# A change to a kernel

A Trainium2 kernel in raw Bass. Each change is traced through the code before it is run; then its result is given, and at the end why.

## The inputs

The reference program's inputs, by name, type and shape:

~~~text
x: float32 [64, 256, 256]
ctx_768: float32 [64, 120, 192]
L0_xattn_Wq: float32 [256, 256]
L0_xattn_Wk: float32 [192, 256]
L0_xattn_Wv: float32 [192, 256]
L0_xattn_Wo: float32 [256, 256]
L0_xattn_bo: float32 [256]
L0_ffn_ln1_g: float32 [256]
L0_ffn_ln1_b: float32 [256]
L0_ffn_w1: float32 [1024, 256]
L0_ffn_b1: float32 [1024]
L0_ffn_ln2_g: float32 [1024]
L0_ffn_ln2_b: float32 [1024]
L0_ffn_w2: float32 [256, 1024]
L0_ffn_b2: float32 [256]
~~~

## The kernel

This version passes the check below. Parts that the changes do not touch are left out, as marked.

~~~python
from contextlib import ExitStack
import numpy as np
import concourse.bass as bass
from concourse import mybir
P = 128
ALU = mybir.AluOpType
ACT = mybir.ActivationFunctionType
AX = mybir.AxisListType
F32 = mybir.dt.float32
F16 = mybir.dt.float16
BF16 = mybir.dt.bfloat16
HEADS = 8
LN_EPS = 1e-5
QMAX = 127.0
CLIP = 1e-5
MAGIC = 12582912.0
HALF_ONE = 1536.0
MAGIC_H = MAGIC + float(0x6600)
def live(b, n):
    return not isinstance(b, int) or 0 <= b < n
def after(eng, sem, count):
    if not (isinstance(count, int) and count <= 0):
        eng.wait_ge(sem, count)
def steps(eng, first, last, skew_first, skew_last, body, unroll=2, aside={}):
    skew_last -= (skew_last - skew_first) % unroll
    for i in range(first, skew_first):
        body(i, i % unroll)
        if i in aside:
            aside[i]()
    with eng.Fori(skew_first, skew_last - unroll + 1, unroll) as i:
        for n in range(unroll):
            body(i + n, n)
    for i in range(skew_last, last):
        body(i, i % unroll)
        if i in aside:
            aside[i]()
def xattn_ffn(nc, KV, x, x_t, ctx_t_in, wq, wk, wv, wo, bo, ln1_g, ln1_b, w1, b1, ln2_g, ln2_b, w2, b2, out):
    NB, ROWS, D = x.shape
    KP = ctx_t_in.shape[3]
    F = w1.shape[2]
    T = ROWS // P
    C = D // P
    FC = F // P
    HD = D // HEADS
    HC = HEADS // C
    HALF = P // 2
# ... lines 47 to 52 stand in the diff
        def sb(name, shape, dt=F32, scope=ctx):
            return scope.enter_context(nc.sbuf_tensor(name, shape, dt))
        def sem(name):
            return ctx.enter_context(nc.semaphore(name))
        banks = ctx.enter_context(nc.psum_tensor("banks", [P, 8, 512], F32))
        bank = [banks[:, n, :] for n in range(4)]
        pair_a = banks[:, 4:6, :]
        pair_b = banks[:, 6:8, :]
        ident_h = sb("ident_h", [P, P], F16)
# ... lines 62 to 72 left out
        neg_half = sb("neg_half", [P, 2 * T])
        w1_t = sb("w1_t", [P, C, F], BF16)
        w2_t = sb("w2_t", [P, FC, D], BF16)
# ... lines 76 to 85 left out
        h_dq = sb("h_dq", [P, NB, T])
# ... lines 87 to 95 left out
        bias_load = sem("bias_load")
# ... lines 97 to 110 left out
        w_out_done = sem("w_out_done")
# ... lines 112 to 141 left out
        on_done = sem("on_done")
        y_ps = sem("y_ps")
        xr_done = sem("xr_done")
        x1_done = sem("x1_done")
# ... lines 146 to 198 left out
        w2_sum = sb("w2_sum", [P, D], BF16)
        neg_one = sb("neg_one", [P, P], F16)
# ... lines 201 to 211 stand in the diff
        h_res2 = sb("h_res2", [P, NB, T])
        table = sb("table", [P, 1])
        gains_loaded = sem("gains_loaded")
        w2_summed = sem("w2_summed")
# ... lines 216 to 222 left out
        u_ps = sem("u_ps")
        gelu_done = sem("gelu_done")
        gnm_done = sem("gnm_done")
        ssq_done = sem("ssq_done")
        gve_done = sem("gve_done")
        gr_done = sem("gr_done")
        g_centred = sem("g_centred")
# ... lines 230 to 237 stand in the diff
        gt_done = sem("gt_done")
        y2_ps = sem("y2_ps")
        out_done = sem("out_done")
        stored = [sem(f"stored{r}") for r in range(4)]
        last_max = sem("last_max")
        last_inv = sem("last_inv")
        last_qs = sem("last_qs")
        last_quant = sem("last_quant")
        last_y = sem("last_y")
# ... lines 247 to 260 left out
        b1_part = sb("b1_part", [P, 3, F // P], BF16, scope=early_mem)
        wq_sb = sb("wq_sb", [P, C, D], scope=early_mem)
        r_diag = sb("r_diag", [P, P, T], scope=early_mem)
        early_mem.close()
        ffn_mem = ctx.enter_context(ExitStack())
# ... lines 266 to 273 stand in the diff
        k_t = sb("k_t", [P, 2, C, KP], scope=late_mem)
        v_sb = sb("v_sb", [KV, 4, D], scope=late_mem)
# ... lines 276 to 298 stand in the diff
        FFN_L0, FFN_L1, FFN_END = 8, NB - 3, NB + 3
        N_CONST = 7
# ... lines 301 to 304 left out
        with nc.Block() as block:
            @block.sync
            def _(sp):
                def load_rows():
                    for dst, src in ((g1_bc, ln1_g), (b1n_bc, ln1_b), (b2_bc, b2)):
                        sp.dma_start(dst[:, :], src.rearrange("(a n) -> a n", a=1).to_broadcast([P, D])).then_inc(rows_load, 16)
# ... lines 311 to 347 left out
                def attn(i, n):
# ... lines 349 to 368 left out
                    if live(b, NB):
                        after(sp, x1_stored[r], (b - r) * 4)
                        sp.dma_start(xr[:, r, :, :], x[b].rearrange("(t p) n -> p t n", p=P)).then_inc(xr_loaded[r], 16)
                    b, r = i - 4, n
                    if live(b, NB):
                        sp.wait_ge(b2_done, b + 1)
                        sp.dma_start(out[b].rearrange("(t p) n -> p t n", p=P), xr[:, r, :, :]).then_inc(x1_stored[r], 16)
# ... lines 376 to 380 left out
                steps(sp, A0, NB + 5, L0, L1, attn, 4, aside)
# ... lines 382 to 387 stand in the diff
                for n, b in enumerate((NB - 2, NB - 1)):
                    for t in range(T):
                        store_last(b, t, n * T + t + 1)
                sp.wait_ge(last_stored, 16 * 2 * T)
            @block.gpsimd
            def _(pool):
# ... lines 394 to 398 left out
                for m, value in ((neg_half, -0.5), (eps_t, LN_EPS), (inv_d3, 1.0 / D ** 3),
                                 (var_mul, (1.0 + LN_EPS) / D), (var_add, LN_EPS * LN_EPS)):
                    pool.memset(m[:, :], value).then_inc(s_const, 1)
                pool.memset(head_map[:, :, :, :], 0.0).then_inc(s_map, 1)
# ... lines 403 to 409 stand in the diff
                    m, part = n // 2, n % 2
                    raw = (w1_raw, w2_raw)[m][:, :, :].rearrange("p a n -> p (a n)")[:, part * C * F // 2:(part + 1) * C * F // 2]
                    return m, raw
                def round_weight(n):
# ... lines 414 to 416 left out
                    pool.tensor_scalar(raw, raw, w_inv[:, m:m + 1], MAGIC, ALU.mult, ALU.add).then_inc(w_rounded, 1)
# ... lines 418 to 458 left out
                def quantise(b, r):
                    q = r % 2
                    pool.wait_ge(h_scaled, b + 1)
                    pool.tensor_copy(h_dq[:, b, :], h_cl[:, q, :])
                    for t in range(T):
                        last = pool.tensor_scalar(h[:, r, t, :], h[:, r, t, :], h_qs[:, q, t:t + 1], MAGIC,
                                                  ALU.mult, ALU.add)
                    last.then_inc(hq_done, 1)
# ... lines 467 to 505 left out
                def store(b, r):
                    pool.wait_ge(out_done, b * T + T)
                    pool.dma_start(out[b].rearrange("(t p) n -> p t n", p=P), res[:, r, :, :],
                                   accum_op=ALU.add).then_inc(stored[r], 16)
# ... lines 510 to 540 stand in the diff
                    pool.tensor_tensor(f_r[:, m % 2, :], f_ve[:, m % 2, :], neg_half[:, 0:T], ALU.pow).then_inc(f_r_done, 1)
# ... lines 542 to 574 stand in the diff
                store(NB - 4, 0)
                store(NB - 3, 1)
                for r in range(4):
                    pool.wait_ge(stored[r], NB * 4 if r < 2 else NB * 4 - 16)
            @block.vector
            def _(dve):
                dve.memset(ones[:, :], 1.0).then_inc(s_const, 1)
                dve.memset(neg_one[:, :], -HALF_ONE).then_inc(s_const, 1)
# ... lines 583 to 661 left out
                def attn(i, n):
# ... lines 663 to 704 left out
                    if live(b, NB):
# ... lines 706 to 711 left out
                        dve.tensor_tensor(q_t[:, p, :, :].rearrange("p m (t n) -> p m t n", t=T),
                                          q_p.rearrange("p m (t n) -> p m t n", t=T),
                                          r_bc[:, p, :].rearrange("p (n t) -> p t n", t=T).unsqueeze(1).to_broadcast([P, C, T, P]),
                                          ALU.mult).then_inc(q_done, 1)
# ... lines 716 to 754 stand in the diff
                    for t in range(T):
                        last = dve.bn_stats(f_st[:, p, t, :], xr[:, r, t, :])
                    last.then_inc(x1_stats, 1)
                    dve.wait_ge(x1_stats, b - NB + 3)
                    for t in range(T):
                        last = dve.bn_aggr(f_mv[:, p, t, :], f_st[:, p, t, :])
                    last.then_inc(x1_aggr, 1)
                    dve.wait_ge(x1_aggr, b - NB + 3)
                    dve.tensor_scalar(f_ve[:, p, :], f_mv[:, p, :, 1], 1.0 + LN_EPS, LN_EPS * LN_EPS,
                                      ALU.mult, ALU.add).then_inc(last_ve, 1)
# ... lines 765 to 772 left out
                def affine_h(b, r, between=None):
# ... lines 774 to 788 left out
                    dve.tensor_scalar(h_cl[:, p, :], h_max[:, p, :], CLIP, 1.0 / QMAX,
                                      ALU.max, ALU.mult).then_inc(h_clipped, 1)
                    dve.wait_ge(h_clipped, b + 1)
                    dve.reciprocal(h_qs[:, p, :], h_cl[:, p, :]).then_inc(h_scaled, 1)
# ... lines 793 to 797 left out
                statistics(NB - 2, 2)
# ... lines 799 to 837 stand in the diff
                dve.wait_ge(b2_done, NB)
                dve.wait_ge(stored[2], (NB - 4) * 4)
# ... lines 840 to 850 stand in the diff
                act.dma_start(wq_sb[:, :, :], wq.rearrange("(c p) n -> p c n", p=P)).then_inc(wq_load, 16)
# ... lines 852 to 855 left out
                def place_weight(n):
                    m, part = n // 2, n % 2
# ... lines 858 to 878 left out
                def cast_rows(b, r):
                    act.wait_ge(hq_done, b + 1)
                    after(act, turned[r], (b - r) * 4)
                    act.activation(hq[:, r, :, :], h[:, r, :, :], ACT.Copy, bias=-MAGIC).then_inc(hq_cast, 1)
# ... lines 883 to 916 left out
                def attn(i, n):
# ... lines 918 to 928 left out
                    if live(b, NB):
                        after(act, r_chain, 2 * b - 3)
                        act.wait_ge(x_loaded[p], (b - p) * 8 + 16)
                        for t in range(T):
                            act.activation(x_sq[:, p, t, :], x_in[:, p, t, :], ACT.Copy,
                                           accum_out=x_sum[:, p, t:t + 1]).then_inc(x_summed, 1)
                        for t in range(T):
                            act.wait_ge(x_summed, b * T + t + 1)
                            act.activation(x_sq[:, p, t, :], x_in[:, p, t, :], ACT.Square, scale=-float(D),
                                           bias=x_sum[:, p, t:t + 1], accum_out=x_dev[:, p, t:t + 1]).then_inc(x_ssq, 1)
                    if isinstance(i, int) and i == NB - 1:
                        bias_turned(0, 0)
                    if live(i, NB) and not (isinstance(i, int) and i == 0):
# ... lines 942 to 1008 stand in the diff
                aside[NB - 2] = copy_weight_sum
                steps(act, A0, NB, L0, L1, attn, 4, aside)
                logarithms(NB - 1)
# ... lines 1012 to 1043 stand in the diff
                def strip(j):
                    return slice(32 * j, 32 * j + 32)
                pe.wait_ge(s_const, N_CONST)
                pe.wait_ge(wq_load, 16)
                for c in range(C):
                    last = pe.matmul(bank[1][:, 0:D], ones[:, :], wq_sb[:, c, :], start=(c == 0), stop=(c == C - 1))
                last.then_inc(wq_sum, 1)
# ... lines 1051 to 1063 left out
                def sum_weights():
# ... lines 1065 to 1068 left out
                    for f in range(FC):
                        last = pe.matmul(w2s_p, ident_b[:, :], w2_t[:, f, :], start=(f == 0), stop=(f == FC - 1))
                    last.then_inc(w2s_ps, 1)
                aside = {-2: row_maps, 0: last_loads, W_STEP + 12: sum_magnitudes}
                def rows_up(b, n):
                    pe.wait_ge(bt_done, b + 2 - n % 2)
# ... lines 1075 to 1093 stand in the diff
                        for c in range(C):
                            pe.matmul(u_p[t][:, cols], h_t[:, 0, t * C + c, :], w1_t[:, c, cols],
                                      start=(c == 0), stop=False, skip_group_check=True)
                    for m in range(F // 512):
                        cols = slice(m * 512, (m + 1) * 512)
                        last = pe.matmul(u_p[t][:, cols], bias_st[32 * t:32 * t + NBIAS, 0, :],
                                         bias_mov[32 * t:32 * t + NBIAS, cols], start=False, stop=True, skip_group_check=True)
                    last.then_inc(u_ps, 1)
                def turn_bias(b):
# ... lines 1103 to 1145 stand in the diff
                    pe.wait_ge(k_done, b + 1)
                    for c in range(C):
                        for j in range(HC):
                            last = pe.matmul(sc_p[:, j, c, :], k_t[strip(j), p, c, :], q_t[strip(j), p, c, :],
                                             start=(c == 0), stop=False, skip_group_check=True)
                    last.then_inc(raw_ps, 1)
                def turn_first_minima():
                    pe.wait_ge(max_done, 1)
                    pe.transpose(nmt_first_p, nm_part[:, :, :].rearrange("p j n -> p (j n)"), ident_h[:, :]).then_inc(nmt_ps, 1)
# ... lines 1155 to 1232 left out
                def attn(i, n):
# ... lines 1234 to 1272 left out
                    if isinstance(i, int) and i == NB - 1:
                        pe.wait_ge(bias_load, 16 * HC)
# ... lines 1275 to 1281 left out
                values(NB - 1, 3)
                first_rows_up(1)
# ... lines 1284 to 1292 stand in the diff
                for r in range(4):
# ... lines 1294 to 1316 stand in the diff
def laid_out(inputs):
# ... lines 1318 to 1342 left out
~~~

## The check

Each version is built for the chip and then run in the instruction-level simulator with its race detector on. The run must end, and the outputs must be finite and agree with the reference within bounds. A version can fail by a data race, a semaphore race, a deadlock, NaN or inf, wrong values, a read of memory that it has not written, or a refusal by the build. The simulator fills memory that was never written with NaN and refuses most reads of bytes that still belong to an earlier tile. The race detector takes semaphore waits and drains, with what follows from them, as order. Queue order serves between TensorE's matmuls and transposes, except in the row-tile case below; on another engine it does not order a compute instruction's write after an earlier compute instruction's read, whatever the distance. It also counts as data races, when nothing orders them, two engines on one PSUM bank and 32-partition quadrant, reads included; two matmuls from different row tiles of one tiling mode into one bank and quadrant; and two Pool instructions in which different Q7 cores both read or both write the same 16 partitions, the cores being counted from each operand's start partition. A wait on an engine's compute instruction covers its earlier compute instructions. Most reads of SBUF or PSUM bytes last written under another tensor's name are refused, padding included.

## Change 1, to the kernel above

~~~diff
--- before.py
+++ after.py
@@ -47,6 +47,7 @@
     RB = ROWS // 32
     SCALE = float(HD) ** -0.5
     NBIAS = 6
+    PART = 256
     b1_rows = nc.dram_tensor("b1_rows", [NBIAS, F], BF16, kind="Internal").ap()
     r_rows = nc.dram_tensor("r_rows", [NB, ROWS], F32, kind="Internal").ap()
     with ExitStack() as ctx:
@@ -201,11 +202,12 @@
         g_sum = sb("g_sum", [P, 2, T])
         g_nm = sb("g_nm", [P, 2, T])
         g_ssq = sb("g_ssq", [P, 2, T])
-        g_ve = sb("g_ve", [P, 2, T])
-        g_r = sb("g_r", [P, 2, T])
+        g_vm = sb("g_vm", [P, 2, 2 * T])
+        g_rq = sb("g_rq", [P, 2, 2 * T])
+        powers = sb("powers", [P, 2 * T])
         g_max = sb("g_max", [P, 4, T])
-        g_inv = sb("g_inv", [P, 2, T])
-        g_qs = sb("g_qs", [P, 2, T])
+        last_scale = sb("last_scale", [P, T])
+        last_inverse = sb("last_inverse", [P, T])
         g_dq = sb("g_dq", [P, 4, T])
         h_inv = sb("h_inv", [P, NB, T])
         h_res = sb("h_res", [P, NB, T])
@@ -230,8 +232,12 @@
         g_affine = sem("g_affine")
         g_maxed = sem("g_maxed")
         floor_set = sem("floor_set")
-        g_inverted = sem("g_inverted")
-        gqs_done = sem("gqs_done")
+        gmx_done = sem("gmx_done")
+        powers_set = sem("powers_set")
+        part_centred = sem("part_centred")
+        part_done = sem("part_done")
+        b_placed = sem("b_placed")
+        g_turned = [sem(f"g_turned{p}") for p in range(2)]
         gdq_done = sem("gdq_done")
         gq_done = sem("gq_done")
         gt_ps = sem("gt_ps")
@@ -266,8 +272,9 @@
         g2_bc = sb("g2_bc", [P, F], scope=ffn_mem)
         b2n_bc = sb("b2n_bc", [P, F], scope=ffn_mem)
         bias_st = sb("bias_st", [P, 2, P], BF16, scope=ffn_mem)
-        g = sb("g", [P, 2, T, F], scope=ffn_mem)
         gn_low = sb("gn_low", [P, 2, T, F + 4], scope=ffn_mem)
+        nq = sb("nq", [P, 2, T, F], F16, scope=ffn_mem)
+        part = sb("part", [P, 2, T, PART], scope=ffn_mem)
         late_mem = ExitStack()
         probs = sb("probs", [KV, 2, HC, C, ROWS], scope=late_mem)
         q_t = sb("q_t", [P, 2, C, ROWS], scope=late_mem)
@@ -276,23 +283,20 @@
         log_sum = sb("log_sum", [P, C, ROWS], scope=late_mem)
         inv_sum = sb("inv_sum", [P, C, ROWS], scope=late_mem)
         late_mem.close()
-        res = sb("res", [P, 4, T, D], scope=ffn_mem)
-        g_t = sb("g_t", [P, T, FC, P], F16, scope=ffn_mem)
-        g_t_last = sb("g_t_last", [P, T, FC, P], F16, scope=ffn_mem)
+        res = h
+        g_t = sb("g_t", [P, 4, T, FC, P], F16, scope=ffn_mem)
         g_dev = sb("g_dev", [P, T, F], BF16, scope=ffn_mem)
         gn_high = sb("gn_high", [P, 2, T, F + 4], scope=ffn_mem)
         gn_rows = [gn_low[:, 0, :, :], gn_low[:, 1, :, :], gn_high[:, 0, :, :], gn_high[:, 1, :, :]]
         gn = [a[:, :, 0:F] for a in gn_rows]
         gn_floor = [a[:, :, F:F + 1] for a in gn_rows]
         gn_floored = [a[:, :, 0:F + 1] for a in gn_rows]
-        gn_half = [a.bitcast(F16) for a in gn_rows]
-        gt_p = banks[:, 0:T, :].bitcast(F16).rearrange("p t (f n) -> p t f n", n=P)
-        gt_words = banks[:, 0:T, :]
-        y2_last = [bank[3][:, 0:D], pair_a[:, 0, 0:D]]
-        g_t_last_words = g_t_last[:, :, :, :].rearrange("p t f n -> p t (f n)").bitcast(F32)
-        g_t_words = g_t[:, :, :, :].rearrange("p t f n -> p t (f n)").bitcast(F32)
+        late_gt = {NB - 4: banks[:, 6:8, :], NB - 3: banks[:, 4:6, :], NB - 2: banks[:, 0:2, :], NB - 1: banks[:, 6:8, :]}
+        b2n_p = banks[:, 0:T, :].rearrange("p t n -> p (t n)")
         y2_p = bank[2].rearrange("p (t n) -> p t n", t=T)
         y2_tiles = [y2_p[:, t, :] for t in range(T)]
+        y2_other = [bank[3][:, t * D:(t + 1) * D] for t in range(T)]
+        y2_of = {NB - 4: y2_other, NB - 2: y2_other, NB - 1: [banks[:, 4, 0:D], banks[:, 5, 0:D]]}
         biast_p = bank[3][:, 512 - P:512]
         u_p = [pair_a.rearrange("p a n -> p (a n)"), pair_b.rearrange("p a n -> p (a n)")]
         A0, L0, L1 = -5, 28, NB - 5
@@ -382,6 +386,13 @@
                 for r in range(4):
                     sp.wait_ge(x1_stored[r], NB * 4)
                 sp.wait_ge(bias_load, 16 * HC)
+                def ffn(j, n):
+                    b, p = j - 2, n % 2
+                    after(sp, y2_ps, b - 3)
+                    for t in range(T):
+                        sp.wait_ge(gq_done, b * T + t + 1)
+                        sp.dma_start(g_t[:, b % 4, t, :, :], nq[:, p, t, :], transpose=True).then_inc(g_turned[p], 16)
+                steps(sp, 2, NB - 2, FFN_L0, NB - 6, ffn, 4)
                 def store_last(b, t, count):
                     sp.wait_ge(last_out, count)
                     sp.dma_start(out[b].rearrange("(t p) n -> p t n", p=P)[:, t, :], res[:, b % 4, t, :]).then_inc(last_stored, 16)
@@ -403,7 +414,10 @@
                 pool.wait_ge(s_map, 1)
                 pool.affine_select(out=head_map[:, :, :, :], in_=head_map[:, :, :, :], compare_op=ALU.not_equal, fill=1.0,
                                    base=0, pattern=[[-RB, C], [-32, HC], [-1, RB]], channel_multiplier=1).then_inc(s_map, 1)
+                pool.memset(powers[:, 0:T], -0.5).then_inc(powers_set, 1)
+                pool.memset(powers[:, T:2 * T], -1.0).then_inc(powers_set, 1)
                 pool.wait_ge(s_const, N_CONST)
+                pool.wait_ge(powers_set, 2)
                 def bias_here():
                     pool.wait_ge(s_load, 16 * 2)
                 def weight_part(n):
@@ -510,31 +524,44 @@
                 def out_scale(b, r):
                     pool.tensor_tensor(g_dq[:, r, :], g_max[:, r, :], w_out[:, 0:1].to_broadcast([P, T]),
                                        ALU.mult).then_inc(gdq_done, 1)
-                def quantise_rows(t, r):
+                def quantise_rows(t, r, scale):
                     p = r % 2
-                    pool.tensor_scalar(gn[r][:, t, :], gn[r][:, t, :], g_qs[:, p, t:t + 1], MAGIC_H,
+                    pool.tensor_scalar(nq[:, p, t, :], gn[r][:, t, :], scale, HALF_ONE,
                                        ALU.mult, ALU.add).then_inc(gq_done, 1)
+                def quantise_batch(b, r):
+                    pool.wait_ge(gr_done, b + 3)
+                    if isinstance(b, int) and b == 0:
+                        pool.wait_ge(w_out_done, 1)
+                    if isinstance(b, int) and b == NB - 2:
+                        pool.wait_ge(gt_ps, T)
+                    else:
+                        after(pool, g_turned[r % 2], 16 * (b - r % 2))
+                    out_scale(b, r)
+                    for t in range(T):
+                        quantise_rows(t, r, g_rq[:, r % 2, T + t:T + t + 1])
+                def gain_part(b, t, n):
+                    pool.wait_ge(part_centred, b * T + t + 1)
+                    pool.tensor_tensor(gn[n][:, t, F - PART:F], part[:, n % 2, t, :],
+                                       g2_bc[:, F - PART:F], ALU.mult).then_inc(part_done, 1)
+                def first_scales(b):
+                    pool.wait_ge(gve_done, b + 1)
+                    pool.tensor_tensor(g_rq[:, b % 2, 0:T], g_vm[:, b % 2, 0:T], powers[:, 0:T], ALU.pow).then_inc(gr_done, 1)
+                def scales(b, p):
+                    pool.wait_ge(g_affine, (b - 1) * T)
+                    pool.wait_ge(gve_done, b + 1)
+                    pool.wait_ge(gmx_done, b - 1)
+                    pool.tensor_tensor(g_rq[:, p, :], g_vm[:, p, :], powers[:, :], ALU.pow).then_inc(gr_done, 1)
+                def last_scales():
+                    pool.wait_ge(gmx_done, NB - 1)
+                    pool.tensor_tensor(g_rq[:, 0, T:2 * T], g_vm[:, 0, T:2 * T], powers[:, T:2 * T], ALU.pow).then_inc(gr_done, 1)
                 def ffn(j, n):
-                    p, q = n % 2, 1 - n % 2
-                    r3 = (n + 3) % 4
-                    b = j - 1
-                    if live(b, NB):
-                        if live(j, NB):
-                            pool.wait_ge(g_affine, j * T + T)
-                        pool.wait_ge(gqs_done, b + 1)
-                        if isinstance(j, int) and j == 1:
-                            pool.wait_ge(w_out_done, 1)
-                        out_scale(b, r3)
-                        for t in range(T):
-                            quantise_rows(t, r3)
-                    b = j + 1
-                    if live(b, NB):
-                        after(pool, g_affine, j * T)
-                        pool.wait_ge(gve_done, b + 1)
-                        pool.tensor_tensor(g_r[:, q, :], g_ve[:, q, :], neg_half[:, 0:T], ALU.pow).then_inc(gr_done, 1)
-                    b, r = j - 4, n
-                    if live(b, NB):
-                        store(b, r)
+                    gain_part(j, 0, n)
+                    b = j - 6
+                    if live(b, NB):
+                        store(b, (n + 2) % 4)
+                    gain_part(j, 1, n)
+                    scales(j, n % 2)
+                    quantise_batch(j - 2, (n + 2) % 4)
                 def power(b, m):
                     pool.wait_ge(h_affine, b - 1)
                     pool.wait_ge(last_ve, b - NB + 3)
@@ -542,33 +569,37 @@
                 steps(pool, A0, NB, L0, L1, attn, 4, aside)
                 scale_rows(NB - 3, 1)
                 pool.wait_ge(h_affine, NB - 2)
-                pool.wait_ge(on_done, NB)
                 add_bo(NB - 1, 3)
+                quantise(NB - 3, 1)
                 add_b2(NB - 4, 0)
+                power(NB - 2, 2)
                 pool.wait_ge(h_centred, NB - 1)
                 add_b2(NB - 3, 1)
-                ffn(-1, 3)
-                power(NB - 2, 2)
-                ffn(0, 0)
-                quantise(NB - 3, 1)
+                for t in range(T):
+                    gain_part(0, t, 0)
+                first_scales(0)
+                quantise(NB - 2, 2)
                 add_b2(NB - 2, 2)
-                ffn(1, 1)
+                for t in range(T):
+                    gain_part(1, t, 1)
+                first_scales(1)
                 power(NB - 1, 3)
-                quantise(NB - 2, 2)
                 add_b2(NB - 1, 3)
-                ffn(2, 2)
+                for t in range(T):
+                    gain_part(2, t, 2)
+                scales(2, 0)
                 quantise(NB - 1, 3)
+                quantise_batch(0, 0)
                 for r in range(4):
                     pool.wait_ge(x1_stored[r], NB * 4)
                 ffn(3, 3)
-                steps(pool, 4, NB - 1, FFN_L0, FFN_L1, ffn, 4)
-                pool.wait_ge(g_affine, NB * T)
-                pool.wait_ge(gqs_done, NB - 1)
-                out_scale(NB - 2, 2)
-                for t in range(T):
-                    quantise_rows(t, 2)
+                steps(pool, 4, NB, FFN_L0, FFN_L1, ffn, 4)
+                last_scales()
+                quantise_batch(NB - 2, 2)
+                store(NB - 6, 2)
                 pool.wait_ge(last_qs, 1)
-                quantise_rows(0, 3)
+                pool.wait_ge(gt_ps, 2 * T)
+                quantise_rows(0, 3, last_scale[:, 0:1])
                 store(NB - 5, 3)
                 pool.wait_ge(last_max, T)
                 out_scale(NB - 1, 3)
@@ -716,39 +747,37 @@
                     b = i - 1
                     if live(b, NB):
                         weigh(b, q)
-                def invert_largest(j, n):
+                def centre(j, t, n):
+                    dve.wait_ge(ssq_done, j * T + t + 1)
+                    if t == 0:
+                        after(dve, gq_done, (j - 3) * T)
+                    dve.scalar_tensor_tensor(out=gn[n][:, t, 0:F - PART], in0=u_p[t][:, 0:F - PART], scalar=g_nm[:, n % 2, t:t + 1],
+                                             in1=g2_bc[:, 0:F - PART], op0=ALU.add, op1=ALU.mult).then_inc(g_centred, 1)
+                    if isinstance(j, int) and j < 4 and t == 0:
+                        dve.memset(gn_floor[n], CLIP).then_inc(floor_set, 1)
+                def affine(j, n):
                     p = n % 2
-                    after(dve, gqs_done, j - 1)
-                    dve.wait_ge(g_maxed, j + 1)
-                    dve.reciprocal(g_inv[:, p, :], g_max[:, n, :]).then_inc(g_inverted, 1)
-                def centre(j, n):
-                    p = n % 2
-                    dve.wait_ge(gnm_done, j + 1)
-                    after(dve, gt_ps, (j - 3) * T)
-                    for t in range(T):
-                        dve.scalar_tensor_tensor(out=gn[n][:, t, :], in0=g[:, p, t, :], scalar=g_nm[:, p, t:t + 1],
-                                                 in1=g2_bc[:, :], op0=ALU.add, op1=ALU.mult).then_inc(g_centred, 1)
-                        if t == 0 and not (isinstance(j, int) and j < 5):
-                            invert_largest(j - 1, (n + 3) % 4)
-                    if isinstance(j, int) and j < 4:
-                        dve.memset(gn_floor[n], CLIP).then_inc(floor_set, 1)
-                def ffn(j, n, centred=False):
-                    p = n % 2
-                    if not centred:
-                        centre(j, n)
+                    offset = b2n_bc[:, :] if isinstance(j, int) and j < 4 else b2n_p
+                    if isinstance(j, int) and j == 4:
+                        dve.wait_ge(b_placed, 1)
                     dve.wait_ge(gr_done, j + 1)
                     for t in range(T):
+                        dve.wait_ge(part_done, j * T + t + 1)
                         dve.wait_ge(g_centred, j * T + t + 1)
-                        dve.scalar_tensor_tensor(out=gn[n][:, t, :], in0=gn[n][:, t, :], scalar=g_r[:, p, t:t + 1],
-                                                 in1=b2n_bc[:, :], op0=ALU.mult, op1=ALU.add).then_inc(g_affine, 1)
+                        dve.scalar_tensor_tensor(out=gn[n][:, t, :], in0=gn[n][:, t, :], scalar=g_rq[:, p, t:t + 1],
+                                                 in1=offset, op0=ALU.mult, op1=ALU.add).then_inc(g_affine, 1)
+                def largest_rows(j, n):
                     if isinstance(j, int) and j < 4:
                         dve.wait_ge(floor_set, j + 1)
                     after(dve, gdq_done, j - 3)
                     dve.wait_ge(g_affine, j * T + T)
                     dve.tensor_reduce(g_max[:, n, :], gn_floored[n], AX.X, ALU.max,
                                       apply_absolute_value=True).then_inc(g_maxed, 1)
-                    if isinstance(j, int) and (j < 4 or j == NB - 1):
-                        invert_largest(j, n)
+                def ffn(j, n):
+                    centre(j, 0, n)
+                    largest_rows(j - 1, (n + 3) % 4)
+                    centre(j, 1, n)
+                    affine(j, n)
                 def statistics(b, r):
                     p = r % 2
                     dve.wait_ge(x1_done, b + 1)
@@ -799,39 +828,38 @@
                 centre_h(NB - 2, 2, [f_mv[:, 0, t, 0:1] for t in range(T)])
                 weigh(NB - 1, 1)
                 dve.wait_ge(gains_loaded, 32)
-                centre(0, 0)
-                ffn(0, 0, True)
-                centre(1, 1)
+                centre(0, 0, 0)
                 affine_h(NB - 2, 2)
+                centre(0, 1, 0)
                 add_y(NB - 1, 3)
-                ffn(1, 1, True)
+                affine(0, 0)
                 statistics(NB - 1, 3)
+                centre(1, 0, 1)
                 centre_h(NB - 1, 3, [f_mv[:, 1, t, 0:1] for t in range(T)])
-                ffn(2, 2)
+                centre(1, 1, 1)
+                largest_rows(0, 0)
+                affine(1, 1)
+                centre(2, 0, 2)
                 affine_h(NB - 1, 3)
+                largest_rows(1, 1)
+                centre(2, 1, 2)
+                affine(2, 2)
                 ffn(3, 3)
                 invert_scales(2)
                 split_last()
-                steps(dve, 4, NB - 1, FFN_L0, FFN_L1, ffn, 4)
-                centre(NB - 1, 3)
-                dve.wait_ge(gr_done, NB)
-                for t in range(T):
-                    dve.wait_ge(g_centred, (NB - 1) * T + t + 1)
-                    dve.scalar_tensor_tensor(out=gn[3][:, t, :], in0=gn[3][:, t, :], scalar=g_r[:, 1, t:t + 1],
-                                             in1=b2n_bc[:, :], op0=ALU.mult, op1=ALU.add).then_inc(g_affine, 1)
+                steps(dve, 4, NB, FFN_L0, FFN_L1, ffn, 4)
                 dve.wait_ge(gdq_done, NB - 4)
-                dve.wait_ge(gqs_done, NB - 2)
-                dve.wait_ge(gq_done, (NB - 2) * T)
                 for t in range(T):
                     dve.wait_ge(g_affine, (NB - 1) * T + t + 1)
                     dve.tensor_reduce(g_max[:, 3, t:t + 1], gn_floored[3][:, t, :], AX.X, ALU.max,
                                       apply_absolute_value=True).then_inc(last_max, 1)
                     dve.wait_ge(last_max, t + 1)
-                    dve.reciprocal(g_inv[:, 1, t:t + 1], g_max[:, 3, t:t + 1]).then_inc(last_inv, 1)
+                    dve.reciprocal(last_inverse[:, t:t + 1], g_max[:, 3, t:t + 1]).then_inc(last_inv, 1)
                     dve.wait_ge(last_inv, t + 1)
-                    dve.tensor_scalar(g_qs[:, 1, t:t + 1], g_inv[:, 1, t:t + 1], QMAX, None, ALU.mult).then_inc(last_qs, 1)
+                    dve.tensor_scalar(last_scale[:, t:t + 1], last_inverse[:, t:t + 1], QMAX, None, ALU.mult).then_inc(last_qs, 1)
                 dve.wait_ge(last_qs, T)
-                dve.tensor_scalar(gn[3][:, 1, :], gn[3][:, 1, :], g_qs[:, 1, 1:2], MAGIC_H, ALU.mult, ALU.add).then_inc(last_quant, 1)
+                dve.wait_ge(gt_ps, 2 * T)
+                dve.tensor_scalar(nq[:, 1, 1, :], gn[3][:, 1, :], last_scale[:, 1:2], HALF_ONE, ALU.mult, ALU.add).then_inc(last_quant, 1)
                 def add_residual(b, t, r, y):
                     dve.scalar_tensor_tensor(out=res[:, r, t, :], in0=y[t], scalar=g_dq[:, r, t:t + 1],
                                              in1=xr[:, r, t, :], op0=ALU.mult, op1=ALU.add).then_inc(last_out, 1)
@@ -840,11 +868,11 @@
                 dve.wait_ge(y2_ps, NB - 1)
                 dve.wait_ge(gdq_done, NB)
                 for t in range(T):
-                    add_residual(NB - 2, t, 2, y2_tiles)
+                    add_residual(NB - 2, t, 2, y2_of[NB - 2])
                 dve.wait_ge(stored[3], (NB - 4) * 4)
                 for t in range(T):
                     dve.wait_ge(last_y, t + 1)
-                    add_residual(NB - 1, t, 3, y2_last)
+                    add_residual(NB - 1, t, 3, y2_of[NB - 1])
             @block.scalar
             def _(act):
                 act.preload_act_table_set("natural_log_exp_and_others")
@@ -942,67 +970,59 @@
                         exponentials(i, p, range(HC))
                     if live(i - 2, NB):
                         row_statistics(i - 2, p, (n + 2) % 4)
+                def gelu(b, t, p):
+                    act.wait_ge(u_ps, b * T + t + 1)
+                    act.activation(u_p[t], u_p[t], ACT.Gelu, scale=h_dq[:, b, t:t + 1],
+                                   accum_out=g_sum[:, p, t:t + 1]).then_inc(gelu_done, 1)
                 def deviation(b, t, p):
                     act.wait_ge(gelu_done, b * T + t + 1)
-                    act.activation(g_dev[:, t, :], g[:, p, t, :], ACT.Square, scale=-float(F),
+                    act.activation(g_nm[:, p, t:t + 1], g_sum[:, p, t:t + 1], ACT.Copy, scale=-1.0 / F).then_inc(gnm_done, 1)
+                    after(act, part_done, (b - 2) * T + t + 1)
+                    act.wait_ge(gnm_done, b * T + t + 1)
+                    act.activation(part[:, p, t, :], u_p[t][:, F - PART:F], ACT.Identity,
+                                   bias=g_nm[:, p, t:t + 1]).then_inc(part_centred, 1)
+                    act.activation(g_dev[:, t, :], u_p[t], ACT.Square, scale=-float(F),
                                    bias=g_sum[:, p, t:t + 1], accum_out=g_ssq[:, p, t:t + 1]).then_inc(ssq_done, 1)
-                def gelu(b, t, p):
-                    act.wait_ge(u_ps, b * T + t + 1)
-                    act.activation(g[:, p, t, :], u_p[t], ACT.Gelu, scale=h_dq[:, b, t:t + 1],
-                                   accum_out=g_sum[:, p, t:t + 1]).then_inc(gelu_done, 1)
-                def mean(b, p):
-                    act.wait_ge(gelu_done, b * T + T)
-                    act.activation(g_nm[:, p, :], g_sum[:, p, :], ACT.Copy, scale=-1.0 / F).then_inc(gnm_done, 1)
-                def deviations(b, p):
-                    deviation(b, 0, p)
-                    mean(b, p)
-                    second_deviation(b, p)
-                def second_deviation(b, p):
-                    deviation(b, 1, p)
+                def variance(b, p):
                     after(act, gr_done, b - 1)
                     act.wait_ge(ssq_done, b * T + T)
-                    act.activation(g_ve[:, p, :], g_ssq[:, p, :], ACT.Copy, scale=1.0 / F ** 3, bias=LN_EPS).then_inc(gve_done, 1)
+                    act.activation(g_vm[:, p, 0:T], g_ssq[:, p, :], ACT.Copy, scale=1.0 / F ** 3, bias=LN_EPS).then_inc(gve_done, 1)
+                def step_size(b, r):
+                    after(act, gr_done, b + 1)
+                    act.wait_ge(g_maxed, b + 1)
+                    act.activation(g_vm[:, r % 2, T:2 * T], g_max[:, r, :], ACT.Copy, scale=1.0 / QMAX).then_inc(gmx_done, 1)
                 def bias_turned(b, p):
                     act.wait_ge(bt_ps, b + 2)
                     after(act, u_ps, (b - 2) * T)
                     act.activation(bias_st[:, p, :], biast_p, ACT.Copy).then_inc(bt_done, 2)
-                def quant_scale(b, r):
-                    p = r % 2
-                    after(act, gq_done, (b - 1) * T)
-                    act.wait_ge(g_inverted, b + 1)
-                    act.activation(g_qs[:, p, :], g_inv[:, p, :], ACT.Copy, scale=QMAX).then_inc(gqs_done, 1)
                 def gelus_turned(b):
                     for t in range(T):
-                        act.wait_ge(gt_ps, b * T + t + 1)
-                        after(act, y2_ps, b)
-                        act.activation(g_t_words[:, t, :], gt_words[:, t, :], ACT.Copy).then_inc(gt_done, 1)
+                        act.wait_ge(gt_ps, (b - NB + 4) * T + t + 1)
+                        act.activation(g_t[:, b % 4, t, :, :].rearrange("p f n -> p (f n)").bitcast(F32),
+                                       late_gt[b][:, t, :], ACT.Copy).then_inc(gt_done, 1)
                 def residual(b, t, r):
+                    y = y2_of[b][t] if isinstance(b, int) and b in y2_of else y2_p[:, t, :]
                     act.wait_ge(y2_ps, b + 1)
                     act.wait_ge(gdq_done, b + 1)
                     if t == 0:
                         after(act, stored[r], (b - r) * 4)
-                    act.activation(res[:, r, t, :], y2_p[:, t, :], ACT.Copy, scale=g_dq[:, r, t:t + 1]).then_inc(out_done, 1)
+                    act.activation(res[:, r, t, :], y, ACT.Copy, scale=g_dq[:, r, t:t + 1]).then_inc(out_done, 1)
                 def ffn(j, n):
-                    q = 1 - n % 2
-                    b = j + 1
-                    if live(b, NB):
-                        after(act, g_centred, j * T)
-                        for t in range(T):
-                            gelu(b, t, q)
-                        deviations(b, q)
-                    b = j - 1
-                    if live(b, NB):
-                        quant_scale(b, (n + 3) % 4)
-                    b = j - 3
-                    if live(b, NB):
-                        for t in range(T):
-                            residual(b, t, (n + 1) % 4)
+                    p = n % 2
+                    for t in range(T):
+                        gelu(j, t, p)
+                        deviation(j, t, p)
+                    variance(j, p)
+                    b = j - 2
+                    if live(b, NB):
+                        step_size(b, (n + 2) % 4)
                     b = j + 3
                     if n % 2 == 1 and live(b, NB):
                         bias_turned(b, n // 2)
-                    b = j - 2
-                    if live(b, NB):
-                        gelus_turned(b)
+                    b = j - 5
+                    if live(b, NB):
+                        for t in range(T):
+                            residual(b, t, (n + 3) % 4)
                 def copy_weight_sum():
                     act.wait_ge(w2s_ps, 1)
                     act.activation(w2_sum[:, :], w2s_p, ACT.Copy).then_inc(w2_summed, 1)
@@ -1012,32 +1032,30 @@
                 inverses(NB - 1)
                 act.activation(table[:, :], ones[:, 0:1], ACT.Gelu)
                 act.wait_ge(x1_ssq, (NB - 2) * T)
-                gelu(0, 0, 0)
-                gelu(0, 1, 0)
-                deviations(0, 0)
+                ffn(0, 0)
                 bias_turned(2, 1)
                 cast_rows(NB - 4, 0)
-                for t in range(T):
-                    gelu(1, t, 1)
-                deviations(1, 1)
-                act.wait_ge(g_centred, T)
-                for t in range(T):
-                    gelu(2, t, 0)
-                deviations(2, 0)
                 cast_rows(NB - 3, 1)
-                quant_scale(0, 0)
-                bias_turned(4, 0)
+                ffn(1, 1)
+                cast_rows(NB - 2, 2)
                 ffn(2, 2)
-                cast_rows(NB - 2, 2)
                 ffn(3, 3)
                 cast_rows(NB - 1, 3)
+                act.wait_ge(x1_done, NB)
+                act.wait_ge(on_done, NB)
+                act.activation(b2n_p, b2n_bc[:, :], ACT.Copy).then_inc(b_placed, 1)
                 steps(act, 4, NB, FFN_L0, FFN_L1, ffn, 4)
+                gelus_turned(NB - 4)
+                step_size(NB - 2, 2)
+                for t in range(T):
+                    residual(NB - 5, t, 3)
+                gelus_turned(NB - 3)
+                for t in range(T):
+                    residual(NB - 4, t, 0)
+                gelus_turned(NB - 2)
                 for t in range(T):
                     residual(NB - 3, t, 1)
-                gelus_turned(NB - 2)
-                for t in range(T):
-                    act.wait_ge(gt_ps, (NB - 1) * T + t + 1)
-                    act.activation(g_t_last_words[:, t, :], gt_words[:, t, :], ACT.Copy).then_inc(gt_done, 1)
+                gelus_turned(NB - 1)
             @block.tensor
             def _(pe):
                 low, high = slice(0, HALF), slice(HALF, P)
@@ -1075,19 +1093,19 @@
                     if isinstance(b, int) and b < 6:
                         pe.wait_ge(turned[n], 16 * (b // 4) + 16)
                     for t in range(T):
-                        after(pe, gelu_done, (b - 1) * T + t + 1)
+                        pe.wait_ge(g_centred, (b - 1) * T + t + 1)
+                        pe.wait_ge(ssq_done, (b - 1) * T + t + 1)
                         for m in range(F // 512):
                             cols = slice(m * 512, (m + 1) * 512)
                             for c in range(C):
                                 pe.matmul(u_p[t][:, cols], h_t[:, b, t * C + c, :], w1_t[:, c, cols],
                                           start=(c == 0), stop=False, skip_group_check=True)
-                    for m in range(F // 512):
-                        for t in range(T):
-                            k = 32 * (T * (n % 2) + t)
+                        k = 32 * (T * (n % 2) + t)
+                        for m in range(F // 512):
                             cols = slice(m * 512, (m + 1) * 512)
                             last = pe.matmul(u_p[t][:, cols], bias_st[k:k + NBIAS, n // 2, :],
                                              bias_mov[k:k + NBIAS, cols], start=False, stop=True, skip_group_check=True)
-                    last.then_inc(u_ps, T)
+                        last.then_inc(u_ps, 1)
                 def first_rows_up(t):
                     for m in range(F // 512):
                         cols = slice(m * 512, (m + 1) * 512)
@@ -1103,43 +1121,36 @@
                     after(pe, bt_done, b)
                     pe.matmul(biast_p, bias_row[:, bass.ds(b, 2), :, :].rearrange("p b t n -> p (b t n)"), ident_b[:, :],
                               start=True, stop=True).then_inc(bt_ps, 2)
-                def turn_gelus(b, t, r):
-                    after(pe, gt_done, (b - 1) * T + t + 1)
+                def turn_gelus(b, t):
                     for f in range(FC):
-                        last = pe.transpose(gt_p[:, t, f, :], gn_half[r][:, t, 2 * f * P:2 * (f + 1) * P:2], ident_h[:, :])
+                        last = pe.transpose(late_gt[b][:, t, :].bitcast(F16).rearrange("p (f n) -> p f n", n=P)[:, f, :],
+                                            nq[:, b % 2, t, f * P:(f + 1) * P], ident_h[:, :])
                     last.then_inc(gt_ps, 1)
-                def rows_down(b, t, y, turned_rows, first):
-                    pe.wait_ge(gt_done, b * T + t + 1)
+                def rows_down(b, t, y, r, first):
                     for f in range(FC):
-                        pe.matmul(y[t], turned_rows[:, t, f, :], w2_t[:, f, :],
+                        pe.matmul(y[t], g_t[:, r, t, f, :], w2_t[:, f, :],
                                   start=(first and f == 0), stop=False, skip_group_check=True)
+                def correct(y):
+                    pe.matmul(y, neg_one[:, :], w2_sum[:, :].unsqueeze(1).to_broadcast([P, T, D]),
+                              start=False, stop=True, skip_group_check=True).then_inc(y2_ps, 1)
+                def batch_down(b, r):
+                    after(pe, out_done, b * T)
+                    if isinstance(b, int) and b == 0:
+                        pe.wait_ge(w2_summed, 1)
+                    pe.wait_ge(g_turned[r % 2], 16 * (b - r % 2) + 32)
+                    for t in range(T):
+                        rows_down(b, t, y2_tiles, r, t == 0)
+                    correct(y2_p)
                 def ffn(j, n):
-                    r2 = (n + 2) % 4
                     b = j + 3
                     if n % 2 == 1 and live(b, NB):
                         turn_bias(b)
-                    b = j - 2
-                    if live(b, NB):
-                        if isinstance(b, int) and b == 0:
-                            pe.wait_ge(x1_done, NB)
-                        for t in range(T):
-                            pe.wait_ge(gq_done, b * T + t + 1)
-                            if isinstance(b, int) and b == 0 and t == 1:
-                                pe.wait_ge(on_done, NB)
-                            turn_gelus(b, t, r2)
-                    b = j + 2
-                    if live(b, NB):
-                        rows_up(b, r2)
-                    b = j - 2
-                    if live(b, NB):
-                        after(pe, out_done, b * T)
-                        if isinstance(b, int) and b == 0:
-                            pe.wait_ge(x1_done, NB)
-                            pe.wait_ge(w2_summed, 1)
-                        for t in range(T):
-                            rows_down(b, t, y2_tiles, g_t, t == 0)
-                        pe.matmul(y2_p, neg_one[:, :], w2_sum[:, :].unsqueeze(1).to_broadcast([P, T, D]),
-                                  start=False, stop=True, skip_group_check=True).then_inc(y2_ps, 1)
+                    b = j + 1
+                    if live(b, NB):
+                        rows_up(b, (n + 1) % 4)
+                    b = j - 4
+                    if live(b, NB):
+                        batch_down(b, n)
                 def scores(b, p):
                     after(pe, probs_done, 4 * b)
                     pe.wait_ge(q_done, b + 1)
@@ -1284,9 +1295,8 @@
                 project(NB - 2, 0)
                 pe.wait_ge(split_chain, 10)
                 turn_bias(2)
-                rows_up(1, 1)
                 project(NB - 1, 1)
-                rows_up(2, 2)
+                ffn(0, 0)
                 ffn(1, 1)
                 ffn(2, 2)
                 ffn(3, 3)
@@ -1294,23 +1304,39 @@
                     pe.wait_ge(turned[r], NB * 4)
                 pe.wait_ge(last_split, 5)
                 steps(pe, 4, NB, FFN_L0, FFN_L1, ffn, 4)
-                pe.wait_ge(gq_done, (NB - 2) * T + 1)
-                turn_gelus(NB - 2, 0, 2)
-                pe.wait_ge(out_done, (NB - 2) * T)
-                rows_down(NB - 2, 0, y2_tiles, g_t, True)
-                pe.wait_ge(gq_done, (NB - 2) * T + 2)
-                turn_gelus(NB - 2, 1, 2)
-                pe.wait_ge(gq_done, (NB - 1) * T + 1)
-                turn_gelus(NB - 1, 0, 3)
-                rows_down(NB - 2, 1, y2_tiles, g_t, False)
-                pe.matmul(y2_p, neg_one[:, :], w2_sum[:, :].unsqueeze(1).to_broadcast([P, T, D]),
-                          start=False, stop=True, skip_group_check=True).then_inc(y2_ps, 1)
-                rows_down(NB - 1, 0, y2_last, g_t_last, True)
-                pe.matmul(y2_last[0], neg_one[:, :], w2_sum[:, :], start=False, stop=True, skip_group_check=True).then_inc(last_y, 1)
+                def turn_late(b, t):
+                    pe.wait_ge(gq_done, b * T + t + 1)
+                    turn_gelus(b, t)
+                def late_down(b, t, y, first):
+                    pe.wait_ge(gt_done, (b - NB + 4) * T + t + 1)
+                    rows_down(b, t, y, b % 4, first)
+                pe.wait_ge(g_centred, NB * T)
+                pe.wait_ge(ssq_done, NB * T)
+                for t in range(T):
+                    turn_late(NB - 4, t)
+                turn_late(NB - 3, 0)
+                for t in range(T):
+                    late_down(NB - 4, t, y2_other, t == 0)
+                correct(bank[3].rearrange("p (t n) -> p t n", t=T))
+                turn_late(NB - 3, 1)
+                pe.wait_ge(out_done, (NB - 4) * T)
+                for t in range(T):
+                    late_down(NB - 3, t, y2_tiles, t == 0)
+                correct(y2_p)
+                pe.wait_ge(g_affine, NB * T)
+                for t in range(T):
+                    turn_late(NB - 2, t)
+                pe.wait_ge(out_done, (NB - 3) * T)
+                late_down(NB - 2, 0, y2_other, True)
+                turn_late(NB - 1, 0)
+                late_down(NB - 2, 1, y2_other, False)
+                correct(bank[3].rearrange("p (t n) -> p t n", t=T))
+                late_down(NB - 1, 0, y2_of[NB - 1], True)
+                pe.matmul(y2_of[NB - 1][0], neg_one[:, :], w2_sum[:, :], start=False, stop=True, skip_group_check=True).then_inc(last_y, 1)
                 pe.wait_ge(last_quant, 1)
-                turn_gelus(NB - 1, 1, 3)
-                rows_down(NB - 1, 1, y2_last, g_t_last, True)
-                pe.matmul(y2_last[1], neg_one[:, :], w2_sum[:, :], start=False, stop=True, skip_group_check=True).then_inc(last_y, 1)
+                turn_gelus(NB - 1, 1)
+                late_down(NB - 1, 1, y2_of[NB - 1], True)
+                pe.matmul(y2_of[NB - 1][1], neg_one[:, :], w2_sum[:, :], start=False, stop=True, skip_group_check=True).then_inc(last_y, 1)
 INS = ["x", "x_t", "ctx_t", "L0_xattn_Wq", "L0_xattn_Wk", "L0_xattn_Wv", "L0_xattn_Wo", "L0_xattn_bo",
        "L0_ffn_ln1_g", "L0_ffn_ln1_b", "w1_t", "L0_ffn_b1", "L0_ffn_ln2_g", "L0_ffn_ln2_b",
        "w2_t", "L0_ffn_b2"]
~~~

### Trace

**Step 1. Hunks in order.**
- PART = 256 is added.
- `g_ve`/`g_r` become `g_vm`/`g_rq` of width 2T, with `powers` beside them. `g_inv`/`g_qs` leave; `last_scale` and `last_inverse` arrive.
- Semaphores `gmx_done`, `powers_set`, `part_centred`, `part_done`, `b_placed` and `g_turned[2]` arrive.
- `g` (16 KiB) gives way to `nq` (8 KiB) and `part` (4 KiB). `res` aliases `h`. `g_t` gets four slots.
- PSUM: gelu runs in place in banks 4 to 7, `b2n_p` takes banks 0 and 1, `y2_other` bank 3, `late_gt` banks 6-7, 4-5, 0-1, 6-7.
- SP transposes `nq` by DMA for batches 0 to NB-5.
- Pool: `gain_part`, `scales`, `quantise_batch`; the `on_done` wait before `add_bo(NB-1, 3)` leaves.
- DVE: centre, affine and largest are split. ACT: gelu, deviation, step size. PE: per-tile waits, late transposes.

**Step 2. Quantisation arithmetic.** `nq` is F16 and receives value*scale + 1536, so 1409 to 1663. The F16 spacing there is 1, so the store rounds to integers. `neg_one` is -1536, so `correct` removes the offset. The scale is pow(g_max/127, -1), equal to 127/g_max. The F32 view used by `gelus_turned` sees normal numbers (halves near 0x6600).

**Step 3. `g_rq` on Pool.** Does `scales(j)` overwrite columns T:2T while `quantise_batch(j-4)` still reads them? Queue order does not serve here. In the trip before, `quantise_batch(j-3)` runs `pool.wait_ge(gr_done, b + 3)`, which is j, the count of `scales(j-1)`. That instruction was issued after `quantise_batch(j-4)`, so the wait covers it. First trips: `first_scales(0)`, `first_scales(1)` and `scales(2, 0)` give counts 1, 2, 3, and `quantise_batch(0)` waits 3. Last: `last_scales` makes NB+1, and `quantise_batch(NB-2)` waits NB+1. The same wait protects the tail columns that `gain_part(j)` rewrites. Columns 0:T are protected by `pool.wait_ge(g_affine, (b - 1) * T)`.

**Step 4. `g_vm`, `g_max`.** `variance(b)` waits `gr_done` b-1, which is `scales(b-2)`. `step_size(b)` waits b+1, which is `scales(b)`, the reader of batch b-2's step. DVE `largest_rows(j)` waits `gdq_done` j-3; that Pool work follows `scales(j-2)`, which waited `gmx_done` j-3, so ACT's read is covered too.

**Step 5. PSUM pairs.** DVE `centre(j, t)` waits `ssq_done` j*T+t+1, after ACT's last access to that pair. PE `rows_up` waits both `g_centred` and `ssq_done` of (b-1)*T+t+1. ACT meanwhile works on the other pair. One PSUM input per DVE instruction holds in both `scalar_tensor_tensor` calls, as the Trainium skill's PSUM page demands.

**Step 6. Late banks.** PE waits `g_centred` NB*T and `ssq_done` NB*T before banks 4 to 7 are reused. Banks 0 and 1 wait for `g_affine` NB*T. `late_gt[NB-1]` reuses banks 6 and 7 after `late_down(NB-4)` waited `gt_done` 2. Bank 3 for NB-2 waits `out_done` (NB-3)*T. Banks 4 and 5 for `y2_of[NB-1]` follow `gt_done` 4. All ordered.

**Step 7. DMA transposes.** Each batch adds 32 to `g_turned[p]`. Batch b waits 16*(b - p)+32 in `batch_down`; for b=4, 96, after three even batches. Pool's reuse waits 16*(b - p), so two batches never share the count in flight. SP's slot reuse waits `y2_ps` b-3, the batch b-4 sum. NB-4 to NB-1 go through PE; `nq` reuse there waits `gt_ps` T and 2*T.

**Step 8. Deadlock, opening.** PE `ffn(0, 0)` needs `centre(0, *)`. DVE between them needs `affine_h(NB-2)`, whose `power(NB-2, 2)` stands before Pool's first `gain_part`. ACT `ffn(2, 2)` sits after `cast_rows(NB-2, 2)`, which needs `quantise(NB-2, 2)`, after `first_scales(0)`. `scales(2, 0)` needs `gmx_done` 1, from ACT `ffn(2, 2)`, after `largest_rows(0)`. PE's `turned` wait follows its `ffn(3, 3)`, so rows 4 are issued first. No cycle appears.

**Step 9. `res = h`.** ACT writes `res[:, 0]` in `ffn(5)` after `y2_ps` 1. PE made that after waiting `turned[r]` NB*4, which follows the casts that read `h`. Stores are waited for by `stored[r]`.

**Step 10. New reader of `b2n_bc`.** ACT copies it into `b2n_p` without naming `gains_loaded`. Its `ffn(3, 3)` needed `u_ps` of batch 3, PE needed `g_centred`, and DVE centres only after `dve.wait_ge(gains_loaded, 32)`. The load is covered.

**Step 11. New reader of `g2_bc`.** `gain_part(0, 0)` on Pool reads `g2_bc[:, F - PART:F]`. Which wait orders it after the load? Its only own wait is `pool.wait_ge(part_centred, b * T + t + 1)`, value 1. ACT makes that after gelu(0,0), which waits `u_ps` 1, made by `first_rows_up`; batch 0 has no `g_centred` wait. ACT has no `gains_loaded` wait among printed lines.

Pool's earlier waits on the printed lines: `h_affine` NB-2, `quantise(NB-3)` with `h_scaled` NB-2, `power(NB-2)` with `last_ve` 1, and `h_centred` NB-1. The last two are raised by `statistics(NB-2, 2)` and `centre_h(NB-2, 2, ...)`, both before the DVE's gains wait. The first DVE instruction after that wait is `centre(0, 0, 0)`, and nothing on Pool's path to `gain_part(0, 0)` waits for it. In the old code only DVE read `g2_bc` in the printed lines; the new Pool read got no wait. The DMA page says only the full completion count shows that data landed. So the DMA write and the Pool read are unordered on the printed lines. The line issuing that load is left out, and a hidden wait on ACT or PE could order it.

**Step 12. Remaining places.** The removed `on_done` wait before `add_bo(NB-1, 3)` touches lines left out. `late_mem` begins 4 KiB lower; its overlap with the early tensors cannot be formed. Floor columns are set for j below 4 before `largest_rows`.

**Step 13. Weighing.** The rings, banks and counts close. The one open access is Pool's first read of `g2_bc`, not ordered after its load by any printed wait. The forecast is a data race there, with doubt left for unseen waits.

Verdict before the run: it fails with a data race (chance of passing: 40 in 100).

### Result

The version passed the check. It also gave the right result on a Trainium2 chip.

## Why change 1 passed

A near version failed with a data race:

~~~text
PsumBankConflict: PSUM bank conflict (core 0): DVE READ(banks) and the earlier Activation READ(banks) both use PSUM bank 4, partitions 0-31, and nothing orders them: the earlier instruction is Activation instruction #1101 and engine DVE is only synchronized with Activation instructions through #1098.
Prior Instruction I-5765 : ACT Activation wait:S[gelu_done]>=1 out=[dt.bfloat16@g_dev_set:[[2048, 128], [1, 1024]], dt.float32@g_ssq_set:[[4, 128], [1, 1]]] in=[dt.float32@banks_set+2048:[[4096, 128], [1, 1024]], dt.float32@g_sum_set:[[4, 128], [1, 1]], -1024, 0] func=ActivationFunctionType.Square  update:S[ssq_done]++1
[cut]
~~~

From that version to this one (the hunks that bear on the fault; 8 others are left out):

~~~diff
--- before.py
+++ after.py
@@ -745,12 +748,11 @@
                     if live(b, NB):
                         weigh(b, q)
-                def centre(j, n):
-                    p = n % 2
-                    dve.wait_ge(gnm_done, j + 1)
-                    after(dve, gq_done, (j - 3) * T)
-                    for t in range(T):
-                        dve.scalar_tensor_tensor(out=gn[n][:, t, 0:F - PART], in0=u_p[t][:, 0:F - PART], scalar=g_nm[:, p, t:t + 1],
-                                                 in1=g2_bc[:, 0:F - PART], op0=ALU.add, op1=ALU.mult).then_inc(g_centred, 1)
-                    if isinstance(j, int) and j < 4:
+                def centre(j, t, n):
+                    dve.wait_ge(ssq_done, j * T + t + 1)
+                    if t == 0:
+                        after(dve, gq_done, (j - 3) * T)
+                    dve.scalar_tensor_tensor(out=gn[n][:, t, 0:F - PART], in0=u_p[t][:, 0:F - PART], scalar=g_nm[:, n % 2, t:t + 1],
+                                             in1=g2_bc[:, 0:F - PART], op0=ALU.add, op1=ALU.mult).then_inc(g_centred, 1)
+                    if isinstance(j, int) and j < 4 and t == 0:
                         dve.memset(gn_floor[n], CLIP).then_inc(floor_set, 1)
                 def affine(j, n):
@@ -969,22 +975,11 @@
                     act.activation(u_p[t], u_p[t], ACT.Gelu, scale=h_dq[:, b, t:t + 1],
                                    accum_out=g_sum[:, p, t:t + 1]).then_inc(gelu_done, 1)
-                def mean(b, p):
-                    after(act, g_centred, (b - 1) * T)
-                    act.wait_ge(gelu_done, b * T + T)
-                    act.activation(g_nm[:, p, :], g_sum[:, p, :], ACT.Copy, scale=-1.0 / F).then_inc(gnm_done, 1)
-                def centre_part(b, t, p):
-                    if t == 0:
-                        after(act, part_done, b - 1)
-                        act.wait_ge(gnm_done, b + 1)
+                def deviation(b, t, p):
+                    act.wait_ge(gelu_done, b * T + t + 1)
+                    act.activation(g_nm[:, p, t:t + 1], g_sum[:, p, t:t + 1], ACT.Copy, scale=-1.0 / F).then_inc(gnm_done, 1)
+                    after(act, part_done, (b - 2) * T + t + 1)
+                    act.wait_ge(gnm_done, b * T + t + 1)
                     act.activation(part[:, p, t, :], u_p[t][:, F - PART:F], ACT.Identity,
                                    bias=g_nm[:, p, t:t + 1]).then_inc(part_centred, 1)
-                def gelus(b, p):
-                    for t in range(T):
-                        gelu(b, t, p)
-                    mean(b, p)
-                    for t in range(T):
-                        centre_part(b, t, p)
-                def deviation(b, t, p):
-                    act.wait_ge(gelu_done, b * T + t + 1)
                     act.activation(g_dev[:, t, :], u_p[t], ACT.Square, scale=-float(F),
                                    bias=g_sum[:, p, t:t + 1], accum_out=g_ssq[:, p, t:t + 1]).then_inc(ssq_done, 1)
@@ -1013,24 +1008,20 @@
                         after(act, stored[r], (b - r) * 4)
                     act.activation(res[:, r, t, :], y, ACT.Copy, scale=g_dq[:, r, t:t + 1]).then_inc(out_done, 1)
-                def squares(j, n):
+                def ffn(j, n):
                     p = n % 2
                     for t in range(T):
+                        gelu(j, t, p)
                         deviation(j, t, p)
+                    variance(j, p)
                     b = j - 2
                     if live(b, NB):
                         step_size(b, (n + 2) % 4)
-                    variance(j, p)
                     b = j + 3
                     if n % 2 == 1 and live(b, NB):
                         bias_turned(b, n // 2)
-                def ffn(j, n):
-                    squares(j, n)
                     b = j - 5
                     if live(b, NB):
                         for t in range(T):
                             residual(b, t, (n + 3) % 4)
-                    b = j + 1
-                    if live(b, NB):
-                        gelus(b, 1 - n % 2)
                 def copy_weight_sum():
                     act.wait_ge(w2s_ps, 1)
@@ -1042,21 +1033,16 @@
                 act.activation(table[:, :], ones[:, 0:1], ACT.Gelu)
                 act.wait_ge(x1_ssq, (NB - 2) * T)
-                gelus(0, 0)
-                squares(0, 0)
+                ffn(0, 0)
                 bias_turned(2, 1)
                 cast_rows(NB - 4, 0)
                 cast_rows(NB - 3, 1)
-                gelus(1, 1)
-                squares(1, 1)
+                ffn(1, 1)
                 cast_rows(NB - 2, 2)
-                gelus(2, 0)
-                squares(2, 2)
-                gelus(3, 1)
-                squares(3, 3)
+                ffn(2, 2)
+                ffn(3, 3)
                 cast_rows(NB - 1, 3)
                 act.wait_ge(x1_done, NB)
                 act.wait_ge(on_done, NB)
                 act.activation(b2n_p, b2n_bc[:, :], ACT.Copy).then_inc(b_placed, 1)
-                gelus(4, 0)
                 steps(act, 4, NB, FFN_L0, FFN_L1, ffn, 4)
                 gelus_turned(NB - 4)
~~~

The easiest place to break is the gelu done in place in PSUM, where ACT and DVE both read `u_p[t]`. ACT reads it in `deviation`, for `part` and then for the Square; DVE reads it in `centre`. The line that keeps this right is `dve.wait_ge(ssq_done, j * T + t + 1)`. The Square is ACT's last read of that tile, and a wait on it covers ACT's earlier instructions.

The near version waited with `dve.wait_ge(gnm_done, j + 1)`. In its `gelus`, `mean` stands before both `centre_part` calls, and `squares` follows. So DVE was ordered only through `mean`, which fits the message's #1098: two `centre_part` calls come next, then Square #1101. The message names that Square by `wait:S[gelu_done]>=1` and offset 2048, which is bank 4, tile 0 of batch 0. The DVE instruction is not printed; it is likely the first `centre`.

The deciding rule is the checker's: two engines on one PSUM bank and quadrant conflict, reads included. The Trainium skill's PSUM page agrees and reports that colliding reads mostly return wrong data. The near version on a chip: not run.

For reuse, PE waits on both `g_centred` and `ssq_done` before it writes the pair again.

The trace in hindsight. The forecast was wrong. Step 11 took "nothing on Pool's path to `gain_part(0, 0)` waits for it" as a race on `g2_bc`. Its statement that the printed lines do not order the two stands; the error was to forecast a race from that, with no line to show that no order reaches Pool through the lines left out. The printed path runs through `pool.wait_ge(part_centred, b * T + t + 1)` to ACT's `act.wait_ge(u_ps, b * T + t + 1)` and on to PE's `first_rows_up`. What PE or ACT waited for earlier stands partly outside the print, as does the issue of the load. The step itself said that a hidden wait could order the read, so an open question became the verdict. The pass shows that the checker found no race there; which line orders the read is not shown.

Step 5 had already named the `ssq_done` wait and closed the real risk; the final weighing counted it only among the banks that close. The other counts recheck: 96 in step 7 for batch 4, `gr_done` equal to j in step 3, and the 4 KiB in step 12. The second open point, the `late_mem` overlap in step 12, did not fail either.

To carry over. When an activation is moved to work in place in PSUM and a second engine then reads the bank, check that the second engine waits on the first engine's last read of that bank, not on an earlier result such as the mean.
